# A change to a kernel

A Trainium2 kernel in raw Bass. Each change is traced through the code before it is run; then its result is given, and at the end why.

## The inputs

From the reference program:

~~~python
kernel_name = 'mk_seq_preln_d1_jaxref_r8_cb44a8'
~~~

The reference program's inputs, by name, type and shape:

~~~text
L0_attn_x: float32 [4, 1024, 128]
L0_attn_Wq: float32 [128, 128]
L0_attn_bq: float32 [128]
L0_attn_Wk: float32 [128, 128]
L0_attn_bk: float32 [128]
L0_attn_Wv: float32 [128, 128]
L0_attn_bv: float32 [128]
L0_attn_Wo: float32 [128, 128]
L0_attn_bo: float32 [128]
L0_attn_m: float32 [16]
L0_ffn_router_w: float32 [16, 128]
L0_ffn_gate_up_proj: float32 [16, 128, 256]
L0_ffn_down_proj: float32 [16, 128, 128]
L0_ffn_shared_gate_w: float32 [512, 128]
L0_ffn_shared_up_w: float32 [512, 128]
L0_ffn_shared_down_w: float32 [128, 512]
~~~

## The kernel

This version passes the check below. Parts that the changes do not touch are left out, as marked.

~~~python
from contextlib import ExitStack
import numpy as np
import concourse.bass as bass
from concourse import mybir
ALU = mybir.AluOpType
ACT = mybir.ActivationFunctionType
AX = mybir.AxisListType
F32 = mybir.dt.float32
F32R = mybir.dt.float32r
I32 = mybir.dt.int32
P = 128
def build_block(nc, x, Wq, bq, Wk, bk, Wv, bv, Wo, bo, m, router_w, gate_up, down, shared_gate, shared_up,
                shared_down, out):
    B, S, D = x.shape
    HEADS = m.shape[0]
    HD = D // HEADS
    E, _, F2 = gate_up.shape
    F = F2 // 2
    SF = shared_gate.shape[0]
    T = B * S
    NT = T // P
    TB = S // P
    Q = 4
# ... lines 24 to 47 stand in the diff
        def sb(name, shape, dt=F32):
            return ctx.enter_context(nc.sbuf_tensor(name, shape, dt))
        def sem(name):
            return ctx.enter_context(nc.semaphore(name))
        xres = sb("xres", [P, NT, D])
        h_rows = sb("h_rows", [P, NT, W])
        hT = sb("hT", [P, 2, T], F32R)
# ... lines 55 to 62 left out
        ident = sb("ident", [P, P])
        before = sb("before", [P, P])
        ones = sb("ones", [P, P])
        eps_col = sb("eps_col", [P, 1])
        zero_col = sb("zero_col", [P, 1])
        rwT = sb("rwT", [P, 2, E], F32R)
        sgT = sb("sgT", [P, 2, SF], F32R)
# ... lines 70 to 76 stand in the diff
        yT = sb("yT", [P, 512])
        top = sb("top", [P, NT])
# ... lines 79 to 96 stand in the diff
        ktop = [sb(f"ktop{i}", [P, n]) for i, n in enumerate(sizes)]
# ... lines 98 to 104 stand in the diff
            w_raw = sb_a("w_raw", [P, 2, EC, F2])
            qkv = sb_a("qkv", [P, QRING, Q, QKV])
            sq = sb_a("sq", [P, Q, 2 * D])
            xT = sb_a("xT", [P, 2, Q * P])
            hT_raw = sb_a("hT_raw", [P, 2, Q * P])
            qT = sb_a("qT", [P, RING, Q * P])
            ss = sb_a("ss", [P, 2, Q, 2 * HEADS])
            rn = sb_a("rn", [P, 2, Q, 2 * HEADS])
            vkm = sb_a("vkm", [P, 2, D])
            wb = sb_a("wb", [P, 2, D])
            w_qkv = sb_a("w_qkv", [P, QKV])
            b_qkv = sb_a("b_qkv", [P, QKV])
            center = sb_a("center", [P, P])
# ... lines 118 to 123 stand in the diff
            sg_in = sb_a("sg_in", [P, KC, D])
# ... lines 125 to 143 stand in the diff
        ld_wd, ld_m = sem("ld_wd"), sem("ld_m")
# ... lines 145 to 151 stand in the diff
        var1, std1, rstd1 = sem("var1"), sem("std1"), sem("rstd1")
        center_rdy, wc_mm, wc_rdy, bo_add = sem("center_rdy"), sem("wc_mm"), sem("wc_rdy"), sem("bo_add")
        xT_mm, xT_sb = sem("xT_mm"), sem("xT_sb")
        qkv_mm, qkv_sb, sq_done, ss_done = sem("qkv_mm"), sem("qkv_sb"), sem("sq_done"), sem("ss_done")
        ssum, nrm, rn_rdy = sem("ssum"), sem("nrm"), sem("rn_rdy")
        v_rdy, q_rdy = sem("v_rdy"), sem("q_rdy")
        vk_mm, vkm_rdy, wb_mm, wb_rdy = sem("vk_mm"), sem("vkm_rdy"), sem("wb_mm"), sem("wb_rdy")
        qT_mm, qT_sb, y_mm, x1_rdy = sem("qT_mm"), sem("qT_sb"), sem("y_mm"), sem("x1_rdy")
# ... lines 160 to 182 stand in the diff
        STEPS = NQ + 3
        SPLIT_STEPS = (2, 4, 6, 8)
        def live(c):
            return 0 <= c < NQ
        def attended(s):
            return [c for c in range(NQ) if min(c + 3, NQ + 1) == s]
        def turned(s):
            return [c for c in range(NQ) if min(c + 4, NQ + 2) == s]
        turns = [("x", 0), ("x", 1)]
        for s in range(1, STEPS):
            turns += [("h", c) for c in turned(s)] + [("x", s + 1)] * live(s + 1)
# ... lines 194 to 215 stand in the diff
                sp.dma_start(xres[:, Q * c:Q * c + Q, :], x_rows[:, Q * c:Q * c + Q, :]).then_inc(ld_x[c], 16)
                if c == 0:
                    for n, b in enumerate((bq, bk, bv)):
                        sp.dma_start(b_qkv[:, D * n:D * n + D], b.partition_broadcast(P)).then_inc(ld_b, 16)
                if c == 1:
                    sp.dma_start(b_o[:], bo.partition_broadcast(P)).then_inc(ld_wo, 16)
                    sp.dma_start(w_o[:], Wo).then_inc(ld_wo, 16)
            sp.dma_start(sg_in[:], shared_gate.rearrange("(k f) h -> f k h", f=P)).then_inc(ld_ws, 16)
# ... lines 224 to 264 stand in the diff
            g.memset(eps_col[:], EPS)
            g.memset(zero_col[:], 0.0).then_inc(k_col, 1)
            g.memset(ident[:], 0.0)
            g.memset(before[:], 1.0)
            g.memset(ones[:], 1.0)
# ... lines 270 to 277 stand in the diff
                            pattern=[[1, P]], channel_multiplier=-1)
            g.affine_select(out=head_mask[:], in_=head_mask[:], compare_op=ALU.is_ge, fill=0.0, base=0,
                            pattern=[[-HD, HEADS], [0, HD]], channel_multiplier=1).then_inc(k_pool, 1)
# ... lines 281 to 293 stand in the diff
                            pattern=[[HD, HEADS], [0, HD]], channel_multiplier=-1).then_inc(k_pool, 1)
            def scale_heads(c, col, r_col, done):
                pool.wait_ge(rn_rdy, c + 1)
                v = qkv[:, c % QRING, :, col:col + D].rearrange("p j (n d) -> p j n d", d=HD)
                r = rn[:, c % 2, :, r_col:r_col + HEADS].unsqueeze(3).broadcast_to([P, Q, HEADS, HD])
                g.tensor_tensor(v, v, r, ALU.mult).then_inc(done, 1)
            def add_bo(c):
# ... lines 301 to 305 left out
                g.tensor_tensor(r, r, b_o[:].unsqueeze(1).broadcast_to([P, Q, D]), ALU.add).then_inc(bo_add, 1)
            def hT_lo(c):
                pool.wait_ge(hT_hi_rdy, c + 1)
                g.tensor_tensor(hT[:, 1, 512 * c:512 * c + 512], hT_raw[:, c % 2],
                                hT[:, 0, 512 * c:512 * c + 512].bitcast(F32), ALU.subtract).then_inc(hT_rdy, 1)
# ... lines 311 to 315 left out
            def scale_h(c):
                t = slice(Q * c, Q * c + Q)
                pool.wait_ge(score_rdy, 1)
                pool.wait_ge(xT_mm, turn_no["h", c])
                g.tensor_tensor(h_rows[:, t, 0:D], h_rows[:, t, 0:D], score[:, t].unsqueeze(2).broadcast_to([P, Q, D]),
                                ALU.mult).then_inc(hs_pool, 1)
            for s in range(STEPS):
# ... lines 323 to 327 left out
                if live(s - 1):
                    add_bo(s - 1)
                if s in SPLIT_STEPS:
# ... lines 331 to 338 stand in the diff
                    pool.wait_ge(hs_pool, t // Q + 1)
                else:
                    pool.wait_ge(hs_rdy, t - Q * POOL_QUADS + 1)
                if t >= 2:
# ... lines 343 to 361 stand in the diff
            act.dma_start(m_col[:], m.unsqueeze(1).broadcast_to([HEADS, HD])).then_inc(ld_m, 16)
            for dst, src in ((w_qkv[:, 0:D], Wq), (w_qkv[:, D:2 * D], Wk), (w_qkv[:, 2 * D:QKV], Wv)):
                act.dma_start(dst, src).then_inc(ld_wa, 16)
            act.wait_ge(xT_mm, turn_no["x", 0])
            a.copy(xT[:, 0], ps_xT[:]).then_inc(xT_sb, 1)
# ... lines 367 to 370 left out
            a.activation(m_tmp[:, 3:4], m_tmp[:, 2:3], ACT.Exp, bias=zero_col[:],
                         scale=-float(np.log(S))).then_inc(ach, 1)
# ... lines 373 to 376 left out
            def norm_h(c):
                act.wait_ge(rstd2, c + 1)
                for t in tiles(c):
                    last = a.activation(h_rows[:, t, 0:D], xres[:, t, :], ACT.Identity, bias=nm2[:, t:t + 1],
                                        scale=rs2[:, t:t + 1])
                last.then_inc(h_rdy, 1)
            def xT_copy(c):
# ... lines 384 to 386 left out
                a.copy(xT[:, c % 2], ps_xT[:]).then_inc(xT_sb, 1)
            def hT_hi(c):
# ... lines 389 to 391 left out
                a.copy(hT_raw[:, c % 2], ps_xT[:]).then_inc(xT_sb, 1)
                act.wait_ge(xT_sb, turn_no["h", c])
                a.copy(hT[:, 0, 512 * c:512 * c + 512], hT_raw[:, c % 2]).then_inc(hT_hi_rdy, 1)
# ... lines 395 to 424 left out
            def silu_shared(c, k):
                n = c * KC + k
                act.wait_ge(s_gu_mm, n + 1)
                a.activation(sg_act[:, k % 2], pair[:, 2 * (k % 2)], ACT.Silu).then_inc(s_silu, 1)
# ... lines 429 to 470 left out
            act.wait_ge(score_rdy, 2)
            act.wait_ge(xT_mm, 2 * NQ)
            for t in range(Q * POOL_QUADS, NT):
                row = h_rows[:, t, 0:D]
                a.activation(row, row, ACT.Copy, scale=score[:, t:t + 1]).then_inc(hs_rdy, 1)
            hi_shared(0, 2)
            silu_shared(0, 3)
            def yT_copy(c):
                act.wait_ge(s_dn_mm, (c + 1) * KC)
                a.copy(yT[:], ps_yT[:]).then_inc(yT_sb, 1)
            def shared(lo, hi):
                if lo > 0:
                    hi_shared(lo, 0)
                    for k in range(2, KC):
                        silu_shared(lo, k)
                        hi_shared(lo, k - 1)
                for c in range(lo + 1, hi):
                    silu_shared(c, 0)
                    hi_shared(c - 1, KC - 1)
                    silu_shared(c, 1)
                    hi_shared(c, 0)
                    yT_copy(c - 1)
                    for k in range(2, KC):
# ... lines 494 to 521 stand in the diff
            links = [0]
            def link(ins):
                links[0] += 1
                ins.then_inc(dch, 1)
                dve.wait_ge(dch, links[0])
            def stats(c, st, mv, done):
                for t in tiles(c):
                    last = v.bn_stats(st[:, t, :], xres[:, t, :])
                link(last)
                for t in tiles(c):
                    last = v.bn_aggr(mv[:, t, :], st[:, t, :])
                last.then_inc(done, 1)
# ... lines 534 to 540 left out
            def h_scales(c):
# ... lines 542 to 544 left out
                v.scalar_tensor_tensor(out=nm2[:, t], in0=mv2[:, t, 0], scalar=-1.0, in1=rs2[:, t], op0=ALU.mult,
                                       op1=ALU.mult).then_inc(rstd2, 1)
            def take_qkv(c):
# ... lines 548 to 553 left out
                for j, t in enumerate(tiles(c)):
                    if j % 2 == 0:
                        dve.wait_ge(qkv_mm, 2 * c + j // 2 + 1)
                    last = v.scalar_tensor_tensor(out=qkv[:, c % QRING, j, :], in0=pair[:, j, 0:QKV],
                                                  scalar=rs1[:, t:t + 1], in1=b_qkv[:], op0=ALU.mult, op1=ALU.add)
                    if j % 2:
                        last.then_inc(qkv_sb, 1)
# ... lines 561 to 588 left out
            def act_shared(c, k):
                dve.wait_ge(s_silu, c * KC + k + 1)
                if not (isinstance(c, int) and c == 0 and k < 2):
                    dve.wait_ge(s_spl_rdy, c * KC + k - 1)
                v.tensor_tensor(s_act[:, k % 2], pair[:, 2 * (k % 2) + 1], sg_act[:, k % 2], ALU.mult
                                ).then_inc(s_act_rdy, 1)
# ... lines 595 to 632 left out
            v.engine_nop().then_inc(y_free, 1)
            logits = ps_log[:].rearrange("p (t e) -> p t e", e=E)
            def choose(i):
                t, n = PARTS[i], sizes[i]
                dve.wait_ge(log_mm, t.stop // Q)
                v.tensor_reduce(top[:, t], logits[:, t, :], AX.X, ALU.max).then_inc(top_rdy, 1)
                dve.wait_ge(top_rdy, i + 1)
# ... lines 640 to 653 left out
            def place(i):
# ... lines 655 to 657 left out
                v.tensor_tensor(pos[:, PARTS[i]], first[:, PARTS[i]], ahead[:, PARTS[i]], ALU.add).then_inc(pos_rdy, 1)
            dve.wait_ge(k_pool, 2)
            choose(0)
            act_shared(0, 0)
            act_shared(0, 1)
            lo_shared(0, 0)
            count_ahead(0)
            lo_shared(0, 1)
            choose(1)
            v.tensor_tensor(cnt[:], cnt_part[:, 0], cnt_part[:, 1], ALU.add).then_inc(cnt_rdy, 1)
# ... lines 668 to 698 stand in the diff
                v.tensor_tensor(r, ps_y[:].rearrange("p (j d) -> p j d", d=D), r, ALU.add).then_inc(y_free, 1)
            def shared(lo, hi):
                if lo > 0:
                    lo_shared(lo, 0)
                    for k in range(2, KC):
                        act_shared(lo, k)
                        lo_shared(lo, k - 1)
                for c in range(lo + 1, hi):
                    act_shared(c, 0)
                    lo_shared(c - 1, KC - 1)
                    act_shared(c, 1)
                    lo_shared(c, 0)
                    act_shared(c, 2)
                    lo_shared(c, 1)
                    add_shared(c - 1)
# ... lines 714 to 749 stand in the diff
            pe.wait_ge(k_id, 1)
            def center_weights():
                pe.wait_ge(center_rdy, 1)
                pe.wait_ge(ld_wa, 16 * 3)
                te.matmul(pair[:, 0, 0:QKV], center[:], w_qkv[:], start=True, stop=True).then_inc(wc_mm, 1)
            def turn(src, kind, c):
                n = turn_no[kind, c]
# ... lines 757 to 762 left out
                for j, t in enumerate(tiles(c)):
                    last = te.transpose(ps_xT[:, P * j:P * j + P], src[:, t, 0:D], ident[:])
                last.then_inc(xT_mm, 1)
            def project(c):
# ... lines 767 to 769 left out
                for j in range(Q):
                    if j % 2 == 0 and c >= 1:
                        pe.wait_ge(qkv_sb, 2 * (c - 1) + j // 2 + 1)
                    last = te.matmul(pair[:, j, 0:QKV], xT[:, c % 2, P * j:P * j + P], w_c[:], start=True, stop=True)
                    if j % 2:
                        last.then_inc(qkv_mm, 1)
            def v_by_k(c):
# ... lines 777 to 780 left out
                for j in range(Q):
                    last = te.matmul(ps_vk[:, 0:D], qkv[:, c % QRING, j, 2 * D:QKV], qkv[:, c % QRING, j, D:2 * D],
                                     start=(h == 0 and j == 0), stop=(h == QB - 1 and j == Q - 1))
                last.then_inc(vk_mm, 1)
            def fold_wo(b):
# ... lines 786 to 788 left out
                te.matmul(ps_vk[:, D:2 * D], vkm[:, b % 2], w_o[:], start=True, stop=True).then_inc(wb_mm, 1)
            def turn_q(c):
# ... lines 791 to 795 left out
                for j in range(Q):
                    last = te.transpose(ps_qy[:, P * j:P * j + P], qkv[:, c % QRING, j, 0:D], ident[:])
                last.then_inc(qT_mm, 1)
            def attend(c):
# ... lines 800 to 803 left out
                for j in range(Q):
                    last = te.matmul(ps_qy[:, P * j:P * j + P], qT[:, c % RING, P * j:P * j + P], wb[:, c // QB % 2],
                                     start=True, stop=True)
                last.then_inc(y_mm, 1)
            def split_product(out, lhs, rhs):
                te.matmul(out, lhs[:, 0], rhs[:, 0], start=True, stop=False)
                te.matmul(out, lhs[:, 0], rhs[:, 1], start=False, stop=False)
                return te.matmul(out, lhs[:, 1], rhs[:, 0], start=False, stop=True)
            def route(c):
# ... lines 813 to 815 left out
                for t in tiles(c):
                    last = split_product(ps_log[:, E * t:E * t + E], hT[:, :, P * t:P * t + P], rwT)
                last.then_inc(log_mm, 1)
            def turn_weights(n):
# ... lines 820 to 823 left out
                if n == 3:
                    last = te.transpose(setup_bank[:, 0:E], rw_in[:], ident[0:E, 0:E])
                else:
                    for k in range(KC):
                        src = (sg_in[:, k, :], su_in[:, k, :], sd_in[:, P * k:P * k + P])[n]
                        last = te.transpose(setup_bank[:, P * k:P * k + P], src, ident[:])
                last.then_inc(su_mm, 1)
            def gate_up_shared(c, k):
                n = c * KC + k
                if not (isinstance(c, int) and n < 2):
                    pe.wait_ge(s_act_rdy, n - 1)
                h = hT[:, :, bass.ds(c * 512, 512)]
                split_product(pair[:, 2 * (k % 2)], sgT[:, :, P * k:P * k + P], h)
                split_product(pair[:, 2 * (k % 2) + 1], suT[:, :, P * k:P * k + P], h).then_inc(s_gu_mm, 1)
# ... lines 838 to 848 left out
            for s in range(STEPS):
# ... lines 850 to 855 left out
                if s == NQ + 1:
                    pe.wait_ge(qkv_sb, 2 * NQ)
# ... lines 858 to 880 left out
            pe.wait_ge(cnt_rdy, 1)
            te.matmul(ps_vk[:, 0:E], before[:], cnt[:], start=True, stop=True)
            te.matmul(ps_vk[:, 32:32 + E], ones[:], cnt[:], start=True, stop=True).then_inc(cnt_mm, 1)
            gate_up_shared(0, 3)
            down_shared(0, 1)
            def turn_y(c, first=False):
                pe.wait_ge(yT_sb, c + 1)
                pe.wait_ge(y_free, c + 1)
                for j in range(Q):
                    last = te.transpose(ps_y[:, P * j:P * j + P], yT[:, P * j:P * j + P], ident[:])
                last.then_inc(yT_mm, 1)
            def shared(lo, hi):
                if lo > 0:
                    for k in range(2, KC):
                        gate_up_shared(lo, k)
                        down_shared(lo, k - 2)
                for c in range(lo + 1, hi):
                    gate_up_shared(c, 0)
                    down_shared(c - 1, KC - 2)
                    gate_up_shared(c, 1)
                    down_shared(c - 1, KC - 1)
                    gate_up_shared(c, 2)
                    turn_y(c - 1)
# ... lines 904 to 962 stand in the diff
def kernel(**inputs):
    import concourse.bacc as bacc
    from concourse.bass_utils import run_bass_kernel_spmd
    nc = bacc.Bacc("TRN2", target_bir_lowering=False, num_devices=1)
    arrays = {name: np.ascontiguousarray(inputs[name]) for name in _INS}
    args = [nc.dram_tensor(name, a.shape, F32, kind="ExternalInput").ap() for name, a in arrays.items()]
    out = nc.dram_tensor("out", arrays["L0_attn_x"].shape, F32, kind="ExternalOutput").ap()
    build_block(nc, *args, out)
    return run_bass_kernel_spmd(nc, [arrays], core_ids=[0]).results[0]["out"]
~~~

## The check

Each version is built for the chip and then run in the instruction-level simulator with its race detector on. The run must end, and the outputs must be finite and agree with the reference within bounds. A version can fail by a data race, a semaphore race, a deadlock, NaN or inf, wrong values, a read of memory that it has not written, or a refusal by the build. The simulator fills memory that was never written with NaN and refuses most reads of bytes that still belong to an earlier tile.

## Change 1, to the kernel above

~~~diff
--- before.py
+++ after.py
@@ -24,24 +24,22 @@
     NQ = NT // Q
     QB = TB // Q
     KC = SF // P
-    NG = -(-(NT + E - 1) // Q)
-    SLOT_TILES = NG * Q
-    SLOTS = SLOT_TILES * P
+    NW = NT + E - 1
+    NG = -(-NW // Q)
+    XRING = NQ
+    LAG = E // Q
     QKV = 3 * D
     W = D + 1
     QRING = 2
     RING = 3
     EPS = 1e-5
     EC = 4
-    C1 = 5
-    ZERO_LOADS = 8
-    ZW = SLOT_TILES * W // ZERO_LOADS
-    POOL_FINAL = NQ - 4
     POOL_QUADS = 5
     EARLY = NQ - 2
-    assert D == P and F == P and QB == 2 and NG == 12 and KC == 4
-    x_slots = nc.dram_tensor("x_slots", (SLOTS, W), F32, kind="Internal").ap()
-    y_rows = nc.dram_tensor("y_rows", (1 + T + SLOTS, D), F32, kind="Internal").ap()
+    assert D == P and F == P and QB == 2 and NG == 12 and KC == 4 and LAG == 4
+    x_slots = nc.dram_tensor("x_slots", (T + P, W), F32, kind="Internal").ap()
+    down_rows = down.rearrange("e f h -> (e f) h")
+    out_by_token = out.rearrange("b s d -> (b s) d")
     x_rows = x.rearrange("b (j p) d -> p (b j) d", p=P)
     out_rows = out.rearrange("b (j p) d -> p (b j) d", p=P)
     with ExitStack() as ctx:
@@ -70,7 +68,6 @@
         suT = sb("suT", [P, 2, SF], F32R)
         sdT = sb("sdT", [P, 2, KC * D], F32R)
         w_gu = sb("w_gu", [P, 2, E, F2], F32R)
-        w_dn = sb("w_dn", [P, E, D])
         sg_act = sb("sg_act", [P, 2, 512])
         s_act = sb("s_act", [P, 2, 512])
         s_spl = sb("s_spl", [P, 2, 2, 512], F32R)
@@ -79,18 +76,23 @@
         score = sb("score", [P, NT])
         cnt = sb("cnt", [P, E])
         cnt_part = sb("cnt_part", [P, 2, E])
-        tot_i = sb("tot_i", [P, E], I32)
-        til_i = sb("til_i", [P, E], I32)
-        til = sb("til", [P, E])
-        til_end = sb("til_end", [P, E])
+        tot_i = sb("tot_i", [1, E], I32)
+        til_i = sb("til_i", [1, E], I32)
+        til = sb("til", [1, E])
+        til_end = sb("til_end", [1, E])
+        tot = sb("tot", [1, E])
+        pad = sb("pad", [1, E])
+        end = sb("end", [P, E])
         base = sb("base", [P, 2, E])
         ahead = sb("ahead", [P, NT])
         first = sb("first", [P, NT])
         pos = sb("pos", [P, NT], I32)
-        eid_f = sb("eid_f", [1, SLOT_TILES])
-        eid = sb("eid", [1, NG + 3, 2, Q], I32)
+        past_n = sb("past_n", [1, NG * Q])
+        past_pad = sb("past_pad", [1, NG * Q])
+        win_col = sb("win_col", [1, NG * Q])
+        win_e = sb("win_e", [1, NG * Q], I32)
+        win_c = sb("win_c", [1, NG * Q], I32)
         rank_key = sb("rank_key", [P, NT, E])
-        free_row = sb("free_row", [P, SLOT_TILES])
         PARTS = (slice(0, Q * EARLY), slice(Q * EARLY, NT))
         sizes = [part.stop - part.start for part in PARTS]
         run_mask = [sb(f"run_mask{i}", [P, E, n]) for i, n in enumerate(sizes)]
@@ -98,7 +100,8 @@
         hot = [sb(f"hot{i}", [P, E, n]) for i, n in enumerate(sizes)]
         run = [sb(f"run{i}", [P, E, n]) for i, n in enumerate(sizes)]
         key = [r[:].rearrange("p e t -> p (e t)").rearrange("p (t e) -> p t e", e=E) for r in run]
-        tile_no = sb("tile_no", [1, SLOT_TILES, E])
+        win_no = sb("win_no", [1, NG * Q, E])
+        win_start = sb("win_start", [1, NG * Q])
         with ExitStack() as attention:
             def sb_a(name, shape, dt=F32):
                 return attention.enter_context(nc.sbuf_tensor(name, shape, dt))
@@ -118,6 +121,7 @@
             w_c = sb_a("w_c", [P, QKV])
             b_o = sb_a("b_o", [P, D])
             m_col = sb_a("m_col", [P, 1])
+            zero_rows = sb_a("zero_rows", [P, W])
             m_tmp = sb_a("m_tmp", [P, 4])
             head_mask = sb_a("head_mask", [P, D])
             rw_in = sb_a("rw_in", [E, D])
@@ -125,19 +129,19 @@
             su_in = sb_a("su_in", [P, KC, D])
             sd_in = sb_a("sd_in", [P, SF])
         xgT = sb("xgT", [P, 2, 2, Q * P], F32R)
+        w_dn = sb("w_dn", [P, NW, D])
+        ids = sb("ids", [P, NT])
+        y_all = sb("y_all", [P, T + P])
         e_actT = sb("e_actT", [P, 2, Q * P])
-        xg = sb("xg", [P, 2, Q, W])
-        eg_act = sb("eg_act", [P, 2, Q, F])
-        e_act = sb("e_act", [P, 2, Q, F])
-        yg = sb("yg", [P, SLOT_TILES, D])
-        home = sb("home", [P, SLOT_TILES], I32)
-        away = sb("away", [P, SLOT_TILES])
-        past = sb("past", [1, SLOT_TILES, E])
+        eg_act = sg_act[:].rearrange("p r (j f) -> p r j f", f=F)
+        e_act = s_act[:].rearrange("p r (j f) -> p r j f", f=F)
+        home = sb("home", [P, NT], I32)
+        past = sb("past", [1, NG * Q, E])
         bank = [ctx.enter_context(nc.psum_tensor(f"bank{i}", [P, 512], F32)) for i in range(4)]
         pair = ctx.enter_context(nc.psum_tensor("quad_banks", [P, 4, 512], F32))
         ps_xT, ps_qy, ps_vk, ps_log = bank
         ps_yT, ps_y = bank[0], bank[1]
-        ps_gT, ps_aT, ps_yg = bank[3], bank[1], bank[2]
+        ps_gT, ps_aT, ps_eT, ps_yg = bank[3], bank[1], bank[0], bank[2]
         setup_bank = bank[3]
         ld_x = [sem(f"ld_x{c}") for c in range(NQ)]
         ld_we = [sem(f"ld_we{n}") for n in range(E // EC)]
@@ -145,7 +149,7 @@
         ld_b, ld_wo, ld_wa, ld_ws = sem("ld_b"), sem("ld_wo"), sem("ld_wa"), sem("ld_ws")
         we_hi, we_lo = sem("we_hi"), sem("we_lo")
         k_col, k_id, k_pool, k_ids = sem("k_col"), sem("k_id"), sem("k_pool"), sem("k_ids")
-        z_done, zero_st = sem("z_done"), sem("zero_st")
+        k_set = sem("k_set")
         dch = sem("dch")
         ach = sem("ach")
         m_step = sem("m_step")
@@ -160,23 +164,22 @@
         var2, std2, rstd2, h_rdy = sem("var2"), sem("std2"), sem("rstd2"), sem("h_rdy")
         su_mm, su_cp, su_lo, log_mm = sem("su_mm"), sem("su_cp"), sem("su_lo"), sem("log_mm")
         hT_hi_rdy, hT_rdy = sem("hT_hi_rdy"), sem("hT_rdy")
-        top_rdy, score_rdy, hs_rdy, cnt_rdy, cnt_mm, pos_rdy, eid_rdy = (
+        top_rdy, score_rdy, hs_rdy, cnt_rdy, cnt_mm, pos_rdy, win_rdy = (
             sem("top_rdy"), sem("score_rdy"), sem("hs_rdy"), sem("cnt_rdy"), sem("cnt_mm"), sem("pos_rdy"),
-            sem("eid_rdy"))
+            sem("win_rdy"))
         log_read = sem("log_read")
         hs_pool, scat = sem("hs_pool"), [sem("scat0"), sem("scat1")]
         s_gu_mm, s_silu, s_act_rdy, s_hi, s_spl_rdy, s_dn_mm = (
             sem("s_gu_mm"), sem("s_silu"), sem("s_act_rdy"), sem("s_hi"), sem("s_spl_rdy"), sem("s_dn_mm"))
         yT_sb, yT_mm, y_free = sem("yT_sb"), sem("yT_mm"), sem("y_free")
-        xg_ld = [sem("xg_ld0"), sem("xg_ld1")]
-        gT_mm, gT_sb, e_gu_mm, e_silu, e_act_rdy = (
-            sem("gT_mm"), sem("gT_sb"), sem("e_gu_mm"), sem("e_silu"), sem("e_act_rdy"))
-        gT_hi = sem("gT_hi")
-        aT_mm, aT_sb, e_dn_mm, yg_rdy = sem("aT_mm"), sem("aT_sb"), sem("e_dn_mm"), sem("yg_rdy")
-        away_rdy, home_rdy, back = sem("away_rdy"), sem("home_rdy"), [sem("back0"), sem("back1")]
-        ld_y = [sem(f"ld_y{c}") for c in range(NQ)]
-        fin_pool = sem("fin_pool")
-        fin, out_st = sem("fin"), sem("out_st")
+        xg_ld = [sem(f"xg_ld{r}") for r in range(XRING)]
+        gT_mm, gT_hi, gT_sb, x_pad = sem("gT_mm"), sem("gT_hi"), sem("gT_sb"), sem("x_pad")
+        ld_ids = sem("ld_ids")
+        e_gu_mm, e_silu, e_act_rdy = sem("e_gu_mm"), sem("e_silu"), sem("e_act_rdy")
+        aT_mm, aT_sb, eT_mm, eT_sb, yg_mm, yg_rdy = (
+            sem("aT_mm"), sem("aT_sb"), sem("eT_mm"), sem("eT_sb"), sem("yg_mm"), sem("yg_rdy"))
+        home_rdy, back = sem("home_rdy"), [sem("back0"), sem("back1")]
+        out_st = sem("out_st")
         block = ctx.enter_context(nc.Block())
         def tiles(c):
             return range(Q * c, Q * c + Q)
@@ -194,22 +197,34 @@
         turn_no = {turn: n + 1 for n, turn in enumerate(turns)}
         def slots(dram, g):
             return dram[bass.ds(g * (Q * P), Q * P), :].rearrange("(j p) d -> p j d", p=P)
+        def window_experts(q, engine):
+            _, vals = nc.values_load_multi_w_load_instructions(
+                win_e[0:1, Q * q:Q * q + Q], engines=(engine,), min_val=0, max_val=(E - 1) * D,
+                skip_runtime_bounds_check_because="VectorE made them as D * min(a count of experts, E - 1)")
+            return vals
+        def window_columns(q, engine):
+            _, vals = nc.values_load_multi_w_load_instructions(
+                win_c[0:1, Q * q:Q * q + Q], engines=(engine,), min_val=0, max_val=T,
+                skip_runtime_bounds_check_because="VectorE made them as min(the window's first slot, T)")
+            return vals
         def gate_up_banks(par):
             return pair[:, 2 * par:2 * par + 2, :].rearrange("p a (b n) -> p (a b) n", b=2)
-        def over_groups(step, eng, filler=lambda k: None):
-            step(0, 1, (1, 0))
-            step(1, 0, (2, 1, 0))
-            step(1, 1, (3, 2, 1, 0))
-            step(2, 0)
-            step(2, 1)
-            for i in range(3, NG // 2):
-                step(i, 0)
-                step(i, 1)
-            step(NG // 2, 0, (3, 2, 1))
-            filler(0)
-            step(NG // 2, 1, (3, 2))
-            filler(1)
-            step(NG // 2 + 1, 0, (3,))
+        def windows(q):
+            return range(Q * q, min(Q * q + Q, NW))
+        def over_windows(turn_x, gate_up, turn_act, down, turn_back):
+            turn_x(0)
+            turn_x(1)
+            for k in range(NG + 3):
+                if k >= LAG + 3:
+                    turn_back(k - LAG - 3)
+                if k + 2 < NG:
+                    turn_x(k + 2)
+                if k < NG:
+                    gate_up(k)
+                if 0 <= k - 1 < NG:
+                    turn_act(k - 1)
+                if 0 <= k - 2 < NG:
+                    down(k - 2)
         @block.sync
         def _(sp):
             for c in range(NQ):
@@ -224,41 +239,41 @@
             sp.dma_start(su_in[:], shared_up.rearrange("(k f) h -> f k h", f=P)).then_inc(ld_ws, 16)
             sp.dma_start(sd_in[:], shared_down).then_inc(ld_ws, 16)
             sp.dma_start(rw_in[:], router_w).then_inc(ld_ws, 16)
-            sp.wait_ge(z_done, 1)
-            rows = x_slots.rearrange("(p r) d -> p (r d)", p=P)
-            zeros = w_raw[:, 1].rearrange("p e n -> p (e n)")
-            for i in range(ZERO_LOADS):
-                sp.dma_start(rows[:, i * ZW:(i + 1) * ZW], zeros[:, 0:ZW]).then_inc(zero_st, 16)
+            sp.wait_ge(k_set, 1)
+            sp.dma_start(x_slots[T:T + P, :], zero_rows[:]).then_inc(x_pad, 16)
             for n in range(E // EC):
-                if n == 1:
-                    sp.wait_ge(zero_st, 16 * ZERO_LOADS)
                 if n >= 2:
                     sp.wait_ge(we_lo, n - 1)
                 e = slice(n * EC, n * EC + EC)
                 sp.dma_start(w_raw[:, n % 2], gate_up[e].rearrange("e h f -> h e f")).then_inc(ld_we[n], 16)
-            sp.dma_start(w_dn[:], down.rearrange("e f h -> f e h")).then_inc(ld_wd, 16)
-            def load_group(g, par):
-                sp.dma_start(xg[:, par], slots(x_slots, g)).then_inc(xg_ld[par], 16)
-            def experts(i, par, stages=(3, 2, 1, 0)):
-                g = i * 2 + par
-                if 0 in stages:
-                    if not (isinstance(i, int) and g < 2):
-                        sp.wait_ge(gT_mm, g - 1)
-                        sp.wait_ge(home_rdy, g - 1)
-                    load_group(g, par)
+            sp.wait_ge(win_rdy, 1)
+            for q in range(NG):
+                experts = window_experts(q, mybir.EngineType.SP)
+                for j, n in enumerate(windows(q)):
+                    sp.dma_start(w_dn[:, n, :], down_rows[bass.ds(experts[j], P), :]).then_inc(ld_wd, 16)
+            def store(c):
+                sp.wait_ge(y_free, c + 2)
+                sp.dma_start(out_rows[:, Q * c:Q * c + Q, :], xres[:, Q * c:Q * c + Q, :]).then_inc(out_st, 16)
+            for c in range(NQ - 2):
+                store(c)
             for landed in scat:
                 sp.wait_ge(landed, 16 * NT // 2)
-            experts(0, 0, (0,))
-            over_groups(experts, sp)
+            sp.wait_ge(x_pad, 16)
+            def load_windows(q):
+                cols = window_columns(q, mybir.EngineType.SP)
+                if q >= XRING:
+                    sp.wait_ge(gT_mm, q - XRING + 1)
+                for j, n in enumerate(windows(q)):
+                    sp.dma_start(h_rows[:, n % NT, :], x_slots[bass.ds(cols[j], P), :]).then_inc(xg_ld[q % XRING], 16)
+            sp.wait_ge(win_rdy, 2)
+            load_windows(0)
+            load_windows(1)
+            for c in range(NQ - 2, NQ):
+                store(c)
+            for q in range(2, NG):
+                load_windows(q)
             for landed in back:
-                sp.wait_ge(landed, 16 * SLOT_TILES // 2)
-            y_home = y_rows[1:1 + T, :].rearrange("(j p) d -> p j d", p=P)
-            for c in [c for two in zip(range(POOL_FINAL), range(POOL_FINAL, NQ)) for c in two]:
-                sp.dma_start(h_rows[:, Q * c:Q * c + Q, 0:D], y_home[:, Q * c:Q * c + Q, :]).then_inc(ld_y[c], 16)
-            for c in range(POOL_FINAL):
-                sp.wait_ge(fin_pool, c + 1)
-                sp.dma_start(out_rows[:, Q * c:Q * c + Q, :], xres[:, Q * c:Q * c + Q, :]).then_inc(out_st, 16)
-            sp.wait_ge(out_st, 16 * NQ)
+                sp.wait_ge(landed, 16 * NT // 2)
         @block.gpsimd
         def _(pool):
             g = nc.gpsimd
@@ -270,8 +285,8 @@
             g.memset(head_mask[:], 1.0)
             for mask in run_mask:
                 g.memset(mask[:], 1.0)
-            g.memset(w_raw[:, 1], 0.0).then_inc(z_done, 1)
-            pool.wait_ge(z_done, 1)
+            g.memset(zero_rows[:], 0.0).then_inc(k_set, 1)
+            pool.wait_ge(k_set, 1)
             g.affine_select(out=ident[:], in_=ident[:], compare_op=ALU.not_equal, fill=1.0, base=0,
                             pattern=[[-1, P]], channel_multiplier=1).then_inc(k_id, 1)
             g.affine_select(out=before[:], in_=before[:], compare_op=ALU.is_gt, fill=0.0, base=0,
@@ -281,13 +296,13 @@
             for mask, n in zip(run_mask, sizes):
                 g.affine_select(out=mask[:], in_=mask[:], compare_op=ALU.not_equal, fill=0.0, base=0,
                                 pattern=[[0, E], [1, n]], channel_multiplier=0)
-            g.iota(h_rows[:, :, D], pattern=[[P, NT]], base=1, channel_multiplier=1,
-                   allow_small_or_imprecise_dtypes=True).then_inc(k_ids, 1)
-            g.iota(free_row[:], pattern=[[P, SLOT_TILES]], base=1 + T, channel_multiplier=1,
+            g.iota(h_rows[:, :, D], pattern=[[P, NT]], base=0, channel_multiplier=1,
                    allow_small_or_imprecise_dtypes=True).then_inc(k_ids, 1)
             g.iota(rank_key[:], pattern=[[0, NT], [-1, E]], base=E, channel_multiplier=0,
                    allow_small_or_imprecise_dtypes=True)
-            g.iota(tile_no[:], pattern=[[1, SLOT_TILES], [0, E]], base=0, channel_multiplier=0,
+            g.iota(win_no[:], pattern=[[1, NG * Q], [0, E]], base=0, channel_multiplier=0,
+                   allow_small_or_imprecise_dtypes=True)
+            g.iota(win_start[:], pattern=[[P, NG * Q]], base=0, channel_multiplier=0,
                    allow_small_or_imprecise_dtypes=True)
             pool.wait_ge(k_pool, 1)
             g.affine_select(out=head_mask[:], in_=head_mask[:], compare_op=ALU.is_ge, fill=0.0, base=HD - 1,
@@ -331,8 +346,7 @@
                     split_lo(SPLIT_STEPS.index(s))
             for c in range(POOL_QUADS):
                 scale_h(c)
-            pool.wait_ge(zero_st, 16 * ZERO_LOADS)
-            pool.wait_ge(k_ids, 2)
+            pool.wait_ge(k_ids, 1)
             for t in range(NT):
                 pool.wait_ge(pos_rdy, 1 if t < Q * EARLY else 2)
                 if t < Q * POOL_QUADS:
@@ -343,19 +357,15 @@
                     pool.wait_ge(scat[t % 2], 16 * (t // 2))
                 g.indirect_dma_start(out=x_slots, out_offset=bass.IndirectOffsetOnAxis(ap=pos[:, t:t + 1], axis=0),
                                      in_=h_rows[:, t, :], in_offset=None).then_inc(scat[t % 2], 16)
-            for g_no in range(NG):
-                pool.wait_ge(home_rdy, g_no + 1)
-                pool.wait_ge(yg_rdy, g_no + 1)
-                for n in range(Q * g_no, Q * g_no + Q):
-                    if n >= 2:
-                        pool.wait_ge(back[n % 2], 16 * (n // 2))
-                    g.indirect_dma_start(out=y_rows, out_offset=bass.IndirectOffsetOnAxis(ap=home[:, n:n + 1], axis=0),
-                                         in_=yg[:, n, :], in_offset=None).then_inc(back[n % 2], 16)
-            for c in range(POOL_FINAL):
-                pool.wait_ge(ld_y[c], 16)
-                pool.wait_ge(y_free, c + 2)
-                r = xres[:, Q * c:Q * c + Q, :]
-                g.tensor_tensor(r, r, h_rows[:, Q * c:Q * c + Q, 0:D], ALU.add).then_inc(fin_pool, 1)
+            pool.wait_ge(out_st, 16 * NQ)
+            for n in range(NT):
+                if n % Q == 0:
+                    pool.wait_ge(home_rdy, 1)
+                    pool.wait_ge(yg_rdy, n // Q + 1)
+                if n >= 2:
+                    pool.wait_ge(back[n % 2], 16 * (n // 2))
+                g.indirect_dma_start(out=out_by_token, out_offset=bass.IndirectOffsetOnAxis(ap=home[:, n:n + 1], axis=0),
+                                     in_=xres[:, n, :], in_offset=None, compute_op=ALU.add).then_inc(back[n % 2], 16)
         @block.scalar
         def _(act):
             a = nc.scalar
@@ -494,28 +504,34 @@
                         silu_shared(c, k)
                         hi_shared(c, k - 1)
                 hi_shared(hi - 1, KC - 1)
-                if hi < NQ:
-                    experts(0, 0, (0,))
                 yT_copy(hi - 1)
-            def experts(i, par, stages=(3, 2, 1, 0)):
-                g = i * 2 + par
-                if 0 in stages:
-                    act.wait_ge(gT_mm, g + 1)
-                    a.copy(xgT[:, par, 0], ps_gT[:]).then_inc(gT_hi, 1)
-                if 1 in stages:
-                    act.wait_ge(e_gu_mm, g)
-                    a.activation(eg_act[:, (par - 1) % 2], gate_up_banks((par - 1) % 2)[:, :, 0:F],
-                                 ACT.Silu).then_inc(e_silu, 1)
-                if 3 in stages:
-                    act.wait_ge(e_dn_mm, g - 2)
-                    a.copy(yg[:, bass.ds((g - 3) * Q, Q), :], ps_yg[:].rearrange("p (j d) -> p j d", d=D)
-                           ).then_inc(yg_rdy, 1)
-            shared(0, C1)
-            over_groups(experts, act, lambda k: silu_shared(C1, k))
-            shared(C1, NQ)
-            for c in range(POOL_FINAL, NQ):
-                act.wait_ge(fin, c - POOL_FINAL + 1)
-                act.dma_start(out_rows[:, Q * c:Q * c + Q, :], xres[:, Q * c:Q * c + Q, :]).then_inc(out_st, 16)
+            def x_hi(g):
+                act.wait_ge(gT_mm, g + 1)
+                if g >= 2:
+                    act.wait_ge(e_gu_mm, g - 1)
+                n = len(windows(g)) * P
+                a.copy(xgT[:, g % 2, 0, 0:n], ps_gT[:, 0:n]).then_inc(gT_hi, 1)
+            def silu_experts(q):
+                act.wait_ge(e_gu_mm, q + 1)
+                if q >= 2:
+                    act.wait_ge(e_act_rdy, q - 1)
+                n = len(windows(q))
+                a.activation(eg_act[:, q % 2, 0:n], gate_up_banks(q % 2)[:, 0:n, 0:F], ACT.Silu).then_inc(e_silu, 1)
+            def place_y(q):
+                cols = window_columns(q, mybir.EngineType.Activation)
+                act.wait_ge(eT_mm, q + 1)
+                for j, n in enumerate(windows(q)):
+                    last = a.copy(y_all[:, bass.ds(cols[j], P)], ps_eT[:, P * j:P * j + P])
+                last.then_inc(eT_sb, 1)
+            def nothing(q):
+                pass
+            shared(0, NQ)
+            for landed in scat:
+                act.wait_ge(landed, 16 * NT // 2)
+            act.dma_start(ids[:], x_slots[0:T, D:W].rearrange("(t p) o -> p (t o)", p=P),
+                          allow_slow_non_contiguous=True).then_inc(ld_ids, 16)
+            act.wait_ge(win_rdy, 2)
+            over_windows(x_hi, silu_experts, nothing, place_y, nothing)
         @block.vector
         def _(dve):
             v = nc.vector
@@ -668,31 +684,28 @@
             act_shared(0, 2)
             count_ahead(1)
             dve.wait_ge(cnt_mm, 1)
-            link(v.tensor_scalar(tot_i[:], ps_vk[:, 32:32 + E], float(P - 1), None, ALU.add))
-            link(v.tensor_scalar(til_i[:], tot_i[:], P.bit_length() - 1, None, ALU.logical_shift_right))
-            link(v.tensor_copy(til[:], til_i[:]))
-            link(v.tensor_tensor_scan(til_end[:], ones[:, 0:E], til[:], 0.0, ALU.mult, ALU.add))
-            link(v.tensor_tensor(base[:, 0], til_end[:], til[:], ALU.subtract))
-            link(v.tensor_scalar(base[:, 0], base[:, 0], float(P), -1.0, ALU.mult, ALU.add))
+            link(v.tensor_tensor_scan(end[:], ones[:, 0:E], ps_vk[:, 32:32 + E], 0.0, ALU.mult, ALU.add))
+            link(v.scalar_tensor_tensor(out=base[:, 0], in0=end[:], scalar=-1.0, in1=ps_vk[:, 32:32 + E], op0=ALU.add,
+                                        op1=ALU.subtract))
             link(v.tensor_tensor(base[:, 0], ps_vk[:, 0:E], base[:, 0], ALU.add))
             link(v.tensor_tensor(base[:, 1], cnt_part[:, 0], base[:, 0], ALU.add))
             place(0)
             place(1)
             lo_shared(0, 2)
             act_shared(0, 3)
-            link(v.tensor_tensor(past[:], til_end[0:1, :].unsqueeze(1).broadcast_to([1, SLOT_TILES, E]), tile_no[:],
-                                 ALU.is_le))
-            link(v.tensor_reduce(eid_f[:], past[:], AX.X, ALU.add))
-            by_group = eid_f[:].rearrange("o (g j) -> o g j", j=Q)
-            v.tensor_scalar(eid[:, 3:NG + 3, 0], by_group, float(E - 1), float(D), ALU.min, ALU.mult
-                            ).then_inc(eid_rdy, 1)
-            v.tensor_scalar(eid[:, 1:NG + 1, 1], by_group, float(E - 1), float(D), ALU.min, ALU.mult
-                            ).then_inc(eid_rdy, 1)
-            def add_experts(c):
-                dve.wait_ge(ld_y[c], 16)
-                dve.wait_ge(y_free, c + 2)
-                r = xres[:, Q * c:Q * c + Q, :]
-                v.tensor_tensor(r, r, h_rows[:, Q * c:Q * c + Q, 0:D], ALU.add).then_inc(fin, 1)
+            link(v.tensor_scalar(tot_i[:], ps_vk[0:1, 32:32 + E], float(P - 1), None, ALU.add))
+            link(v.tensor_scalar(til_i[:], tot_i[:], P.bit_length() - 1, None, ALU.logical_shift_right))
+            link(v.tensor_copy(til[:], til_i[:]))
+            link(v.tensor_tensor_scan(til_end[:], ones[0:1, 0:E], til[:], 0.0, ALU.mult, ALU.add))
+            link(v.scalar_tensor_tensor(out=pad[:], in0=til[:], scalar=float(P), in1=ps_vk[0:1, 32:32 + E], op0=ALU.mult,
+                                        op1=ALU.subtract))
+            link(v.tensor_tensor(past[:], til_end[:].unsqueeze(1).broadcast_to([1, NG * Q, E]), win_no[:], ALU.is_le))
+            link(v.tensor_reduce(past_n[:], past[:], AX.X, ALU.add))
+            v.tensor_scalar(win_e[:], past_n[:], float(E - 1), float(D), ALU.min, ALU.mult).then_inc(win_rdy, 1)
+            link(v.tensor_tensor(past[:], past[:], pad[:].unsqueeze(1).broadcast_to([1, NG * Q, E]), ALU.mult))
+            link(v.tensor_reduce(past_pad[:], past[:], AX.X, ALU.add))
+            link(v.tensor_tensor(win_col[:], win_start[:], past_pad[:], ALU.subtract))
+            v.tensor_scalar(win_c[:], win_col[:], float(T), None, ALU.min).then_inc(win_rdy, 1)
             def add_shared(c):
                 dve.wait_ge(yT_mm, c + 1)
                 r = xres[:, bass.ds(c * Q, Q), :]
@@ -714,36 +727,38 @@
                     act_shared(c, 3)
                     lo_shared(c, 2)
                 lo_shared(hi - 1, KC - 1)
-                if hi < NQ:
-                    dve.wait_ge(k_ids, 2)
-                    experts(0, 0, (0,))
-                else:
-                    for c in range(POOL_FINAL, NQ - 1):
-                        add_experts(c)
                 add_shared(hi - 1)
-            def experts(i, par, stages=(3, 2, 1, 0)):
-                g = i * 2 + par
-                if 0 in stages:
-                    dve.wait_ge(xg_ld[par], (i + 1) * 16)
-                    here = bass.ds(g * Q, Q)
-                    v.scalar_tensor_tensor(out=away[:, here], in0=xg[:, par, :, D], scalar=0.0, in1=free_row[:, here],
-                                           op0=ALU.is_equal, op1=ALU.mult).then_inc(away_rdy, 1)
-                    dve.wait_ge(away_rdy, g + 1)
-                    v.tensor_tensor(home[:, here], xg[:, par, :, D], away[:, here], ALU.add).then_inc(home_rdy, 1)
-                    dve.wait_ge(gT_hi, g + 1)
-                    v.tensor_tensor(xgT[:, par, 1], ps_gT[:], xgT[:, par, 0].bitcast(F32), ALU.subtract
-                                    ).then_inc(gT_sb, 1)
-                if 1 in stages:
-                    dve.wait_ge(e_silu, g)
-                    v.tensor_tensor(e_act[:, (par - 1) % 2], gate_up_banks((par - 1) % 2)[:, :, F:F2],
-                                    eg_act[:, (par - 1) % 2], ALU.mult).then_inc(e_act_rdy, 1)
-                if 2 in stages:
-                    dve.wait_ge(aT_mm, g - 1)
-                    v.tensor_copy(e_actT[:, par], ps_aT[:]).then_inc(aT_sb, 1)
-            shared(0, C1)
-            over_groups(experts, dve, lambda k: act_shared(C1, k))
-            shared(C1, NQ)
-            add_experts(NQ - 1)
+            def x_lo(g):
+                n = len(windows(g)) * P
+                dve.wait_ge(gT_hi, g + 1)
+                if g >= 2:
+                    dve.wait_ge(e_gu_mm, g - 1)
+                v.tensor_tensor(xgT[:, g % 2, 1, 0:n], ps_gT[:, 0:n], xgT[:, g % 2, 0, 0:n].bitcast(F32), ALU.subtract
+                                ).then_inc(gT_sb, 1)
+            def act_experts(q):
+                n = len(windows(q))
+                dve.wait_ge(e_silu, q + 1)
+                if q >= 2:
+                    dve.wait_ge(aT_mm, q - 1)
+                v.tensor_tensor(e_act[:, q % 2, 0:n], gate_up_banks(q % 2)[:, 0:n, F:F2], eg_act[:, q % 2, 0:n], ALU.mult
+                                ).then_inc(e_act_rdy, 1)
+            def copy_actT(q):
+                n = len(windows(q)) * P
+                dve.wait_ge(aT_mm, q + 1)
+                if q >= 2:
+                    dve.wait_ge(eT_mm, q - 1)
+                v.tensor_copy(e_actT[:, q % 2, 0:n], ps_aT[:, 0:n]).then_inc(aT_sb, 1)
+            def copy_back(s):
+                if s == 0:
+                    dve.wait_ge(ld_ids, 16)
+                    v.tensor_copy(home[:], ids[:]).then_inc(home_rdy, 1)
+                    dve.wait_ge(out_st, 16 * NQ)
+                dve.wait_ge(yg_mm, s + 1)
+                v.tensor_copy(xres[:, Q * s:Q * s + Q, :], ps_yg[:].rearrange("p (j d) -> p j d", d=D)).then_inc(yg_rdy, 1)
+            def nothing(q):
+                pass
+            shared(0, NQ)
+            over_windows(x_lo, act_experts, copy_actT, nothing, copy_back)
         @block.tensor
         def _(pe):
             te = nc.tensor
@@ -904,59 +919,55 @@
                     down_shared(c, 0)
                     gate_up_shared(c, 3)
                     down_shared(c, 1)
-                if hi < NQ:
-                    experts(0, 0, (0,))
                 down_shared(hi - 1, KC - 2)
                 down_shared(hi - 1, KC - 1)
                 turn_y(hi - 1)
-            def columns(g, which):
-                _, vals = nc.values_load_multi_w_load_instructions(
-                    eid_flat[0:1, bass.ds((g * 2 + which) * Q, Q)], engines=(mybir.EngineType.PE,), min_val=0,
-                    max_val=(E - 1) * D,
-                    skip_runtime_bounds_check_because="VectorE made them as D * min(a count of experts, E - 1)")
-                return vals
-            eid_flat = eid[:].rearrange("o g s j -> o (g s j)")
             gu_cols = w_gu[:].rearrange("p s e c -> p s (e c)")
-            dn_cols = w_dn[:].rearrange("p e c -> p (e c)")
-            def experts(i, par, stages=(3, 2, 1, 0)):
-                g = i * 2 + par
-                if 0 in stages:
-                    pe.wait_ge(xg_ld[par], (i + 1) * 16)
-                    if not (isinstance(g, int) and g == 0):
-                        pe.wait_ge(gT_sb, g)
-                    for j in range(Q):
-                        mm = te.transpose(ps_gT[:, P * j:P * j + P], xg[:, par, j, 0:D], ident[:])
-                    mm.then_inc(gT_mm, 1)
-                if 1 in stages:
-                    cols = columns(g, 1)
+            def turn_x(g):
+                pe.wait_ge(xg_ld[g % XRING], 16 * (len(windows(g)) + Q * (g // XRING)))
+                if g >= 1:
                     pe.wait_ge(gT_sb, g)
-                    for j in range(Q):
-                        mm = split_product(gate_up_banks((par - 1) % 2)[:, j, :],
-                                           xgT[:, (par - 1) % 2, :, P * j:P * j + P],
-                                           gu_cols[:, :, bass.ds(cols[j] * 2, F2)])
-                    mm.then_inc(e_gu_mm, 1)
-                if 3 in stages:
-                    cols = columns(g, 0)
-                    pe.wait_ge(aT_sb, g - 2)
-                    if not (isinstance(g, int) and g == 3):
-                        pe.wait_ge(yg_rdy, g - 3)
-                    for j in range(Q):
-                        mm = te.matmul(ps_yg[:, P * j:P * j + P], e_actT[:, (par - 3) % 2, P * j:P * j + P],
-                                       dn_cols[:, bass.ds(cols[j], D)], start=True, stop=True)
-                    mm.then_inc(e_dn_mm, 1)
-                if 2 in stages:
-                    pe.wait_ge(e_act_rdy, g - 1)
-                    if not (isinstance(g, int) and g == 2):
-                        pe.wait_ge(aT_sb, g - 2)
-                    for j in range(Q):
-                        mm = te.transpose(ps_aT[:, P * j:P * j + P], e_act[:, par, j, :], ident[:])
-                    mm.then_inc(aT_mm, 1)
-            shared(0, C1)
-            pe.wait_ge(eid_rdy, 2)
+                for j, n in enumerate(windows(g)):
+                    last = te.transpose(ps_gT[:, P * j:P * j + P], h_rows[:, n % NT, 0:D], ident[:])
+                last.then_inc(gT_mm, 1)
+            def gate_up_experts(q):
+                experts = window_experts(q, mybir.EngineType.PE)
+                pe.wait_ge(gT_sb, q + 1)
+                if q >= 2:
+                    pe.wait_ge(e_act_rdy, q - 1)
+                for j, n in enumerate(windows(q)):
+                    last = split_product(gate_up_banks(q % 2)[:, j, :], xgT[:, q % 2, :, P * j:P * j + P],
+                                         gu_cols[:, :, bass.ds(experts[j] * 2, F2)])
+                last.then_inc(e_gu_mm, 1)
+            def turn_act(q):
+                pe.wait_ge(e_act_rdy, q + 1)
+                if q >= 1:
+                    pe.wait_ge(aT_sb, q)
+                for j, n in enumerate(windows(q)):
+                    last = te.transpose(ps_aT[:, P * j:P * j + P], e_act[:, q % 2, j, :], ident[:])
+                last.then_inc(aT_mm, 1)
+            def down_experts(q):
+                pe.wait_ge(aT_sb, q + 1)
+                if q >= 1:
+                    pe.wait_ge(eT_sb, q)
+                for j, n in enumerate(windows(q)):
+                    last = te.matmul(ps_eT[:, P * j:P * j + P], w_dn[:, n, :],
+                                     e_actT[:, q % 2, P * j:P * j + P], start=True, stop=True)
+                last.then_inc(eT_mm, 1)
+            def turn_back(s):
+                pe.wait_ge(eT_sb, s + LAG + 1)
+                if s >= 1:
+                    pe.wait_ge(yg_rdy, s)
+                for j in range(Q):
+                    at = P * (Q * s + j)
+                    last = te.transpose(ps_yg[:, P * j:P * j + P], y_all[:, at:at + P], ident[:])
+                last.then_inc(yg_mm, 1)
+            shared(0, NQ)
+            pe.wait_ge(y_free, NQ + 1)
+            pe.wait_ge(win_rdy, 2)
             pe.wait_ge(we_lo, E // EC)
-            pe.wait_ge(ld_wd, 16)
-            over_groups(experts, pe, lambda k: gate_up_shared(C1, k))
-            shared(C1, NQ)
+            pe.wait_ge(ld_wd, 16 * NW)
+            over_windows(turn_x, gate_up_experts, turn_act, down_experts, turn_back)
 _INS = ["L0_attn_x", "L0_attn_Wq", "L0_attn_bq", "L0_attn_Wk", "L0_attn_bk", "L0_attn_Wv", "L0_attn_bv", "L0_attn_Wo",
         "L0_attn_bo", "L0_attn_m", "L0_ffn_router_w", "L0_ffn_gate_up_proj", "L0_ffn_down_proj",
         "L0_ffn_shared_gate_w", "L0_ffn_shared_up_w", "L0_ffn_shared_down_w"]
~~~

### Trace

1. Hunks in order.
- Constants: `NW = NT + E - 1`, `XRING`, `LAG`; `x_slots` becomes (T+P, W); `y_rows` goes; `down_rows` and `out_by_token` are views.
- SBUF: `w_dn` leaves the fixed part; `tot_i` to `til_end` shrink to one partition; `pad`, `end`, `past_n`, `past_pad`, `win_*` are new; `zero_rows` joins the attention scope; after that scope `w_dn`, `ids`, `y_all`, `home`, `past` reuse its bytes; `eg_act`/`e_act` become views of `sg_act`/`s_act`.
- PSUM: `ps_eT` is bank 0.
- Semaphores: `k_set`, `win_rdy`, `x_pad`, `xg_ld[8]`, `ld_ids`, `eT_*`, `yg_mm` replace the old set.
- SP: pad rows, per-window `w_dn` loads, stores, window loads. Pool: smaller setup, accumulating scatter. Act, DVE, PE: all shared work first, then `over_windows`.

2. Sizes. `NG == 12`, `LAG == 4` and `QB == 2` fit E=16, NT=32, NQ=8, T=4096, NW=47, NG=12. `sum ceil(n_e/128)` is at most floor((4096+16·127)/128) = 47, so 47 windows suffice. The last group has 3 windows; `win_e` and `win_c` have 48 entries, so four-value loads stay inside.

3. Slot numbers. `end` is the inclusive scan of counts; base is `end - 1 - tot`, an expert's start minus one, and the old form also carried -1. The scan and the two `scalar_tensor_tensor` calls each have one PSUM tensor input. Positions become compact, 0 to 4095. The table: `past = til_end <= win_no`, its sum is the expert, and `win_c = min(128n - past_pad, T)`, with pad from 0 to 127. Expert 0 with 130 tokens: til 2, pad 126; windows at 0 and 128, then expert 1 at 256-126=130. Correct. Each `link` separates dependent steps.

4. Could DVE read `win_no` or `win_start` early, now that its `k_ids` wait is gone? The iotas precede the Pool instruction that makes `k_pool` 2, and DVE runs `dve.wait_ge(k_pool, 2)` before `choose(0)`. Completion of that later instruction needs all cores, and each core works through its own share in order. Pool itself waits `k_ids` 1 before scattering rows with the id column.

5. Removed zeroing. `k_set` comes after every earlier memset on Pool and gates the selects. `zero_rows` goes to rows 4096 to 4223 only, while scatters hit 0 to 4095; they need no mutual order. SP waits both `scat` semaphores at 256 and `x_pad` at 16 before any window load. A window at T reads zeros, finite.

6. Aliased bytes, per partition. `xgT` 0–8192 covers `w_raw` (2·4·256·4 = 8192). `w_dn` 8192–32256 covers `qkv`, `sq`, `xT` and most of `hT_raw`. Is `w_dn` loaded too early? SP waits `win_rdy` 1; DVE reaches that through `cnt_mm`, hence `choose(1)`, hence all of `log_mm`, hence `hT_rdy`, the last reader of `hT_raw`. `xgT` is first written after `gT_mm`, and PE waits `we_lo` for E//EC before that. `y_all` 32384–49280 covers weights, `b_o` and `zero_rows`; Act writes it only after window loads, which follow `x_pad`. `past` starts about 53504, over the end of `su_in` and `sd_in`; PE turned the setup weights before `cnt_mm`, which DVE waited for. The region ends near 56576 against about 56416 for the attention scope, while `w_dn` (8192) left the fixed part, so space shrinks.

7. Window ring. `h_rows[:, n % 32]`: groups 0–7 fill slots 0–31 after all scatters have landed. Group 8 waits `gT_mm >= 1`, group 11 waits 4, so its slots have been turned. PE waits `16*(len + 4*(g//8))`: g=0: 64; g=8: 128; g=11: 112. These are full totals, and a second load on a semaphore starts only after the first was consumed. The Trainium skill warns that two DMAs in flight can meet a partial count; here only complete totals are waited on, likewise 16·47=752 on `ld_wd`.

8. Pipeline run. PE: turn_x 0, 1; k=0: turn_x(2) needs `gT_sb` 2, then gate_up(0). Act `x_hi(2)` and DVE `x_lo(2)` need `e_gu_mm` 1, which gate_up(0) supplies without them. k=1: turn_x(3) needs `gT_sb` 3, gate_up(1), then turn_act(0) needs `e_act_rdy` 1, produced by DVE at its k=0. k=2: down(0) needs `aT_sb` 1, from DVE k=1. k=3: down(1) needs `eT_sb` 1, from Act k=2. k=7: turn_back(0) needs `eT_sb` 5, from Act's place_y(4) at k=6, fed by down(4) at k=6. k=14: turn_back(7) needs `eT_sb` 12, place_y(11) at k=13. No circle appears.

9. Ring reuse. `eg_act` slot: silu(q) waits `e_act_rdy >= q-1`; `e_act`: `aT_mm >= q-1`; `e_actT`: `eT_mm >= q-1`; `xgT`: `e_gu_mm >= q-1`; gate/up banks: `e_act_rdy >= q-1`. Banks 3, 1, 0, 2 each have a PE wait on the reader's semaphore (`gT_sb`, `aT_sb`, `eT_sb`, `yg_rdy`). Act and DVE reads of bank 3 are ordered by `gT_hi`, of the pair by `e_silu`. The handover from shared work is closed by `pe.wait_ge(y_free, NQ + 1)`: the first nop plus eight adds give 9.

10. Down product and return. `w_dn[f,h]` as lhsT and `e_actT[f,tok]` give [h, tok], both F32. `place_y` writes columns `cols[j]..+128`; tails overrun into the next expert, and the next window overwrites them. May block s be turned before its last writer? After `eT_sb` s+5, remaining windows have n >= 4s+20, starting at least at 128(4s+20) - 16·127 = 512(s+1) + 16. So no later write touches the block, and concurrent Act writes are disjoint from PE's read.

11. Overlapping Act copies: for cols 128 then 130, two consecutive copies write common columns with no wait between. The Trainium skill describes the ScalarE queue as strict FIFO; its stale-data hazard concerns reads after writes, while this is write after write by one engine, with PE reading after the last copy's `eT_sb`. How the detector treats such a pair is not printed, so a residual doubt stays.

12. Output. `store(c)` waits `y_free` c+2, the shared add of c. Pool waits `out_st` 128 before accumulating, and DVE waits 128 before overwriting `xres`. Ids are 128t+p from base 0, matching `out_by_token`; `ids` is loaded after both scatters, copied to int32 `home`, gated by `home_rdy`. The Trainium skill says accumulating DMAs need GpSimd and unique indices; tokens are a permutation, so rows of the two in-flight scatters never meet. Final waits are 256 on each `back`. SP's stores need only shared progress, which asks nothing of SP's later work.

13. Dynamic bounds: `T + P` is the extent of both `x_slots` and `y_all`; 15·128+128 = 2048 fits `down_rows`; 15·256+256 fits `gu_cols`. The `ids` load has 4096 four-byte runs, 256 per engine, slow but under the limit. Builder acceptance of `allow_slow_non_contiguous` and `compute_op` cannot be checked here, and nothing printed opposes it.

14. Weighing. No certain fault was reached. The riskiest access is the dynamic overlapping write to `y_all`, closed by `pe.wait_ge(eT_sb, s + LAG + 1)` together with Act's issue order. The forecast is a pass, with the detector's view of the overlapping copies as the main doubt.

Verdict before the run: it passes the check (chance of passing: 77 in 100).

### Result

The version failed with a data race.

~~~text
RaceCondition: Single-core race (core 0)
WRITE(y_all) without proper synchronization with prior op WRITE(y_all) which is Activation instruction #212, but this WRITE is only synchronized with Activation instructions through #208.
Prior Instruction I-1713 : ACT TensorCopy out=[dt.float32@y_all_set:R[Activation_tmp_1716][[4224, 128], [1, 128]]] in=[dt.float32@bank0_set+128:[[512, 128], [1, 128]]] 
Current Instruction I-1718 : ACT TensorCopy out=[dt.float32@y_all_set:R[Activation_tmp_1721][[4224, 128], [1, 128]]] in=[dt.float32@bank0_set+256:[[512, 128], [1, 128]]] 
~~~

## Trying a fix

Step 11 named this pair. Activation #212 copies `bank0` columns from 128 and the next instruction those from 256, into overlapping `y_all` columns; synchronization reaches only #208. Each copy must signal completion, and the next must wait for it, since later bytes must win.

~~~diff
--- before.py
+++ after.py
@@ -522,6 +522,7 @@
                 act.wait_ge(eT_mm, q + 1)
                 for j, n in enumerate(windows(q)):
-                    last = a.copy(y_all[:, bass.ds(cols[j], P)], ps_eT[:, P * j:P * j + P])
-                last.then_inc(eT_sb, 1)
+                    if n >= 1:
+                        act.wait_ge(eT_sb, n)
+                    a.copy(y_all[:, bass.ds(cols[j], P)], ps_eT[:, P * j:P * j + P]).then_inc(eT_sb, 1)
             def nothing(q):
                 pass
@@ -950,5 +951,5 @@
                 pe.wait_ge(aT_sb, q + 1)
                 if q >= 1:
-                    pe.wait_ge(eT_sb, q)
+                    pe.wait_ge(eT_sb, Q * q)
                 for j, n in enumerate(windows(q)):
                     last = te.matmul(ps_eT[:, P * j:P * j + P], w_dn[:, n, :],
@@ -956,5 +957,5 @@
                 last.then_inc(eT_mm, 1)
             def turn_back(s):
-                pe.wait_ge(eT_sb, s + LAG + 1)
+                pe.wait_ge(eT_sb, min(Q * (s + LAG + 1), NW))
                 if s >= 1:
                     pe.wait_ge(yg_rdy, s)
~~~

`eT_sb` now counts windows, and copy n starts only after n copies have completed, also across groups. TensorE's waits become 4q and at most 47; the last group has 3 windows, so 48 would deadlock and `min` prevents it. Each later increment follows those already counted. The remaining risk is a hidden second fault: the detector's view of `turn_back` reading beside dynamic writes, or of two accumulating scatters in flight. A pass is likelier. Chance of passing: 73 in 100.

The patched version passed the check.

The pass confirms the cause: each overlapping copy now waits for its predecessor, so the patch cures the fault (not run on a chip). It gives up overlap between copies whose columns are disjoint. The wait before a group's first copy adds nothing, since `down_experts` and `eT_mm` already order groups. "The next instruction" is inexact: the message gives I-1713 and I-1718. No hunk was tested alone.

## Why change 1 failed

The rule comes from the message: overlapping ScalarE writes to SBUF need synchronization, and for the check issue order does not count. Before the change, results went to separate slots, `yg[:, bass.ds((g - 3) * Q, Q), :]`. Chip harm is unclear: the Trainium skill calls ScalarE's queue strict FIFO yet reports ACTIVATEs overlapping by about 93 ns. An earlier tail landing last would overwrite valid tokens.

The trace in hindsight. Step 11 went wrong in its weighing. It found the pair, "two consecutive copies write common columns with no wait between", then kept it as a residual doubt because the queue is "strict FIFO" and the hazard it recalled is read after write. Issue order was taken as completion order, without a page stating that for writes. The printed code does put waits between dependent steps of Act and of DVE, though its examples are reads after writes: `hT_hi` waits `xT_sb` on Act's own preceding copy, and DVE's `link` waits `dch` after each dependent step.

Step 10's "the next window overwrites them" leaned on the same unproved order. Step 14 let `pe.wait_ge(eT_sb, s + LAG + 1)` and Act's issue order close the access, though that wait orders PE after Act and not one Act copy after another. Step 10's bound of 512(s+1) + 16 holds, and it is why the patched version could keep `LAG` and only recount the threshold.

To carry over. When a change replaces separate result slots by compact, runtime-placed ranges that overlap, check that a wait or an explicit drain orders each SBUF write after the previous overlapping one, directly or through another engine, even when one engine issues both; a wait after the last write orders only the reader.
